# A change to a kernel

A Trainium2 kernel in raw Bass. Each change is traced through the code before it is run; then its result is given, and at the end why.

## The inputs

From the reference program:

~~~python
kernel_name = 'mk_macaron_d1_jaxref_r2_a18db4'
~~~

The reference program's inputs, by name, type and shape:

~~~text
L0_attn_x: float32 [8, 1024, 512]
L0_attn_Wq: float32 [256, 512]
L0_attn_Wk: float32 [256, 512]
L0_attn_Wv: float32 [512, 512]
L0_attn_Wog: float32 [512, 512]
L0_attn_Wi: float32 [8, 512]
L0_attn_bi: float32 [8]
L0_attn_Wf: float32 [8, 512]
L0_attn_bf: float32 [8]
L0_attn_ln_w: float32 [512]
L0_attn_ln_b: float32 [512]
L0_attn_Wout: float32 [512, 512]
L0_ffn_U1: float32 [512, 128]
L0_ffn_V1: float32 [128, 2048]
L0_ffn_b1: float32 [2048]
L0_ffn_U2: float32 [2048, 128]
L0_ffn_V2: float32 [128, 512]
L0_ffn_b2: float32 [512]
~~~

## The kernel

This version passes the check below. Parts that the changes do not touch are left out, as marked.

~~~python
from contextlib import ExitStack
import concourse.bass as bass
from concourse import mybir
P = 128
F32 = mybir.dt.float32
F32R = mybir.dt.float32r
ALU = mybir.AluOpType
ACT = mybir.ActivationFunctionType
LN_EPS = 1e-5
CELL_EPS = 1e-6
CAP = 15.0
class At:
    def __init__(self, pair, offset):
        self.pair, self.offset = pair, offset
    def __add__(self, k):
        return At(self.pair, self.offset + k)
    @property
    def parity(self):
        return self.offset % 2
    def count(self, per_step, more=0):
        return self.pair * (2 * per_step) + (self.offset * per_step + more)
    def turn(self):
        return self.pair + self.offset // 2
def as_f32(ap):
    return ap.bitcast(F32)
class Handover:
# ... lines 27 to 42 left out
    def deviation(self, nc, pool):
        pool.wait_ge(self.moments, 4)
        nc.gpsimd.tensor_tensor(self.veps[:, :], self.mv[:, :, 1], self.eps[:, :], ALU.add).then_inc(self.veps_done, 1)
        pool.wait_ge(self.veps_done, 1)
        nc.gpsimd.tensor_tensor(self.rstd[:, :], self.veps[:, :], self.half[:, :], ALU.pow).then_inc(self.rstd_done, 1)
class Staging:
# ... lines 49 to 51 left out
    def __init__(self, nc, slots, sources, order, halved, sem):
        self.nc, self.slots, self.sources, self.halved = nc, slots, sources, halved
        self.place = {}
        self.parts = [(k, slice(a, min(a + self.WIDTH, sources[k].shape[1]))) for k, a in order]
        self.loaded = [sem(f"part_loaded{i}") for i in range(self.SLOTS)]
        self.rounded, self.split = sem("part_rounded"), sem("part_split")
    def first_of(self, k):
        return [m for m, _ in self.parts].index(k)
    def behind(self, k, column=None):
        column = self.sources[k].shape[1] - 1 if column is None else column
        return self.parts.index((k, next(c for m, c in self.parts if m == k and c.start <= column < c.stop))) + 1
    def slot(self, i):
        cols = self.parts[i][1]
        return self.slots[:, i % self.SLOTS, 0:cols.stop - cols.start]
    def load(self, act, i):
        k, cols = self.parts[i]
        if i >= self.SLOTS:
            act.wait_ge(self.split, i - self.SLOTS + 1)
        act.dma_start(self.slot(i), self.sources[k][:, cols]).then_inc(self.loaded[i % self.SLOTS], 16)
    def high(self, act, i):
        k, cols = self.parts[i]
        act.wait_ge(self.loaded[i % self.SLOTS], 16 * (i // self.SLOTS + 1))
        self.nc.scalar.activation(self.place[k][0][:, cols], self.slot(i), ACT.Copy, scale=0.5 if k in self.halved else 1.0)\
            .then_inc(self.rounded, 1)
        if i + self.AHEAD < len(self.parts):
            self.load(act, i + self.AHEAD)
    def low(self, dve, i):
        k, cols = self.parts[i]
        dve.wait_ge(self.rounded, i + 1)
        self.nc.vector.scalar_tensor_tensor(self.place[k][1][:, cols], self.slot(i), 0.5 if k in self.halved else 1.0,
                                            as_f32(self.place[k][0][:, cols]), ALU.mult, ALU.subtract).then_inc(self.split, 1)
def ffn_phase(nc, name, x_in, x_out, weights, staging, this, following, next_view, beside, stored, stored_before, at_act_end):
    T, D = x_in.shape
    TOK = 512
    TILES = TOK // P
    KD = D // P
    FT = staging.sources[f"{name} V1"].shape[1] // P
# ... lines 89 to 100 stand in the diff
        def sb(label, shape, dt=F32):
# ... lines 102 to 125 stand in the diff
        turned, xt_hi_done, xt_lo_done = sem("turned"), sem("xt_hi_done"), sem("xt_lo_done")
        p_done, p_hi_done, p_lo_done = sem("p_done"), sem("p_hi_done"), sem("p_lo_done")
        h_done, gelu_done, h_hi_done, h_lo_done = sem("h_done"), sem("gelu_done"), sem("h_hi_done"), sem("h_lo_done")
        h_used, q_hi_done, q_lo_done = sem("h_used"), sem("q_hi_done"), sem("q_lo_done")
        o_done, y_done = sem("o_done"), sem("y_done")
        (u1_hi, u1_lo), (v1_hi, v1_lo), (u2_hi, u2_lo), (v2_hi, v2_lo) = (staging.place[f"{name} {k}"] for k in ("U1", "V1", "U2", "V2"))
# ... lines 132 to 138 stand in the diff
        block = ctx.enter_context(nc.Block())
        def steps(eng, front, step):
            front(At(0, 0))
            step(At(0, 0), 0, True, True, True)
            step(At(0, 1), 1, False, True, True)
            with eng.Fori(0, NB // 2 - 2) as pair:
                for u in (2, 3):
                    step(At(pair, u), None, False, True, True)
            step(At(0, NB - 2), NB - 2, False, True, False)
            step(At(0, NB - 1), NB - 1, False, False, False)
        @block.sync
        def _(sp):
            def part(n, view):
                i = n.pair * 2 + n.offset
                return view[bass.ds(i, 1)].rearrange("a p j d -> (a p) j d")
            def load(n):
                sp.dma_start(x_slot[n.parity][:, :, :], part(n, src)).then_inc(loaded[n.parity], 16)
            def load_behind(n):
                sp.wait_ge(xn_done, n.count(TILES, TILES))
                sp.wait_ge(xb_done, n.count(TILES, TILES))
                load(n + 2)
            def store(n):
                sp.wait_ge(y_done, n.count(TILES, TILES))
                sp.dma_start(part(n, dst), y_out[:, :, :]).then_inc(stored, 16)
            load(At(0, 1))
            if stored_before is not None:
                sp.wait_ge(*stored_before)
            load_behind(At(0, 0))
            if split_here:
                for to, source in weights["late_rows"]:
                    sp.dma_start(to, source).then_inc(weights["late_loaded"], 16)
            load_behind(At(0, 1))
            with sp.Fori(0, NB // 2 - 2) as pair:
                for u in range(2):
                    store(At(pair, u))
                    load_behind(At(pair, u + 2))
            if following is not None:
                sp.wait_ge(xn_done, (NB - 1) * TILES)
                sp.wait_ge(xb_done, (NB - 1) * TILES)
                sp.wait_ge(stored, 16 * (NB - 4))
                following.load(sp, next_view)
            for n in range(NB - 4, NB):
                store(At(0, n))
            if following is None:
# ... lines 183 to 220 stand in the diff
                if split_here:
# ... lines 222 to 247 stand in the diff
        def _(dve):
            def tile_stats(n, j):
                if j == 0:
                    dve.wait_ge(loaded[n.parity], (n.turn() + n.parity) * 16)
                nc.vector.bn_stats(stats[:, j], x_slot[n.parity][:, j]).then_inc(stats_raw, 1)
            def tile_moments(j):
                nc.vector.bn_aggr(mv[:, j], stats[:, j]).then_inc(stats_done, 1)
            def tile_norm(n, j):
                if j == 0:
                    dve.wait_ge(rstd_done, (n + -1).count(1, 1))
# ... lines 258 to 277 stand in the diff
                                            ALU.subtract, ALU.mult).then_inc(xn_done, 1)
# ... lines 279 to 285 stand in the diff
                    staging.low(dve, 1)
                next_statistics(n, 1)
                p_evac(n)
                if split_here:
# ... lines 290 to 331 stand in the diff
            def product(out, w_hi, w_lo, m_hi, m_lo, start, stop):
# ... lines 333 to 408 stand in the diff
    H = 8
    DK, DV = 32, D // H
    DV1 = DV + 1
    C = P
    TOK = 2 * C
    KD = D // P
    G = 2
    HG = H // G
    NS = T // TOK
    GATES = 40
    ROWS = 72
    QK_SCALE = float(DK) ** -0.5
    assert seq == 4 * TOK and NS % 2 == 0 and NS >= 4 and D == 512
    src = x_in.rearrange("(n c p) d -> n p c d", p=P, c=2)
    dst = x_out.rearrange("(n c p) d -> n p c d", p=P, c=2)
    with ExitStack() as ctx:
        def sb(label, shape, dt=F32):
            return ctx.enter_context(nc.sbuf_tensor(f"cell_{label}", shape, dt))
        def sem(label):
            return ctx.enter_context(nc.semaphore(f"cell_{label}"))
        def psum(label, shape):
            return ctx.enter_context(nc.psum_tensor(f"cell_{label}", shape, F32))
        staging.place["out"] = (sb("out_hi", [P, KD * D], F32R), sb("out_lo", [P, KD * D], F32R))
        w = staging.place
        ogw, ogb = sb("ogw", [P, 2, D]), sb("ogb", [P, 2, D])
        wt = sb("wt", [P, G, 2, HG * C])
        a = sb("a", [P, G, HG * C])
        sel_shapes = [weights[f"{k}_source"].shape for k in ("sel_head", "sel_part")]
        raw_sel_head = wt[0:GATES, 0].rearrange("p c n -> p (c n)")[:, 0:sel_shapes[0][1]]
        raw_sel_part = wt[0:GATES, 1].rearrange("p c n -> p (c n)")[:, 0:sel_shapes[1][1]]
        sel_head, sel_part = (sb(f"sel{i}", shape, F32R) for i, shape in enumerate(sel_shapes))
        x_ln = this.x[:, :, :].rearrange("p (u c) d -> p u c d", u=2)
        x_res, y_out = weights["out_buffer"][:, 0:2], weights["out_buffer"][:, 2:4]
        xt_hi, xt_lo = sb("xt_hi", [P, KD, TOK], F32R), sb("xt_lo", [P, KD, TOK], F32R)
        stats, mv, veps, rstd = sb("stats", [P, 2, 6]), sb("mv", [P, 2, 2]), sb("veps", [P, 2]), sb("rstd", [P, 2])
        q_s = sb("q_s", [P, G, TOK])
        q_hi, q_lo = sb("q_hi", [P, G, TOK], F32R), sb("q_lo", [P, G, TOK], F32R)
        q_bd_hi, q_bd_lo = sb("q_bd_hi", [P, G, 2, HG, C], F32R), sb("q_bd_lo", [P, G, 2, HG, C], F32R)
        q_d = sb("q_d", [P, 2, G, TOK])
        k_t = sb("k_t", [P, G, TOK])
        k_hi, k_lo = sb("k_hi", [P, 2, G, TOK], F32R), sb("k_lo", [P, 2, G, TOK], F32R)
# ... lines 450 to 452 left out
        gate = sb("gate", [H, 2, TOK])
        m_run = sb("m_run", [H, TOK + 1])
        log_f, d_sum = sb("log_f", [H, TOK]), sb("d_sum", [H, TOK])
        zeros = sb("zeros", [H, C])
        rows = sb("rows", [96, TOK])
        d_split = sb("d_split", [GATES, 2, TOK], F32R)
# ... lines 459 to 461 left out
        e_d = sb("e_d", [P, 2, G, TOK])
# ... lines 463 to 467 left out
        hot_hi, hot_lo = sb("hot_hi", [P, KD, C], F32R), sb("hot_lo", [P, KD, C], F32R)
        keep_m, keep_c = sb("keep_m", [H, 1]), sb("keep_c", [P, 1])
        wb = [psum(f"wb{i}", [P, 512]) for i in range(2)]
        gb = psum("gb", [P, 512])
        d_bc = psum("d_bc", [P, HG, TOK])
        s_b = psum("s_b", [P, 512])
        n_b = psum("n_b", [P, G, 512])
# ... lines 475 to 478 left out
        names = """sel_loaded sel_rounded made stats_raw stats_done veps_done rstd_done xn_done turned xt_hi_done xt_lo_done
            gates_done tanh_done chain keep_m_done rows_turned cols_done e_cols_done exp_d_mm e_d_done
            q_mm q_done q_hi_done q_lo_done k_mm k_done k_hi_done k_lo_done v_mm v_done og_mm og_tanh_done og_done ogw_done kt_mm k_w_done q_d_done
            d_bc_done e_done wt_done s_done a_done n_done den_step h_done c_done keep_c_done keep_c_turned bd_done
            h_stats_raw h_stats_done h_veps_done h_rstd_done h_norm_done h_scaled_done ho_done
            hot_mm hot_hi_done hot_lo_done y_mm y_done res_loaded q_bd_done"""
        S = {k: sem(k) for k in names.split()}
# ... lines 486 to 488 left out
        OUT_PARTS = range(staging.first_of("out"), staging.behind("out"))
        NEXT_PARTS = range(staging.first_of("ffn2 U1"), staging.behind("ffn2 V2"))
        mask, head_mask = weights["mask"], weights["head_mask"]
        ident, minus_half = weights["ident"], weights["minus_half"]
# ... lines 493 to 503 left out
        def _(sp):
            def part(n, view):
                return view[bass.ds(n.pair * 2 + n.offset, 1)].rearrange("a p c d -> (a p) c d")
            def load_ln(n):
                sp.dma_start(x_ln[:, n.parity], part(n, src)).then_inc(ln_loaded[n.parity], 16)
            def load_res(n):
                sp.dma_start(x_res[:, :, :], part(n, src)).then_inc(S["res_loaded"], 16)
            def step(n, res, ln):
# ... lines 512 to 514 left out
                sp.wait_ge(S["y_done"], n.count(2, 2))
                sp.dma_start(part(n, dst), y_out[:, :, :]).then_inc(stored, 16)
# ... lines 517 to 534 left out
        def _(pool):
# ... lines 536 to 539 left out
            nc.gpsimd.memset(as_f32(d_split[:, :, :]), 0.0).then_inc(S["made"], 1)
# ... lines 541 to 544 left out
            def x_rstd(n):
                pool.wait_ge(S["stats_done"], (n + -2).count(2, 2))
                nc.gpsimd.tensor_tensor(veps[:, :], mv[:, :, 1], weights["ln_eps"][:, 0:2], ALU.add).then_inc(S["veps_done"], 1)
# ... lines 548 to 555 left out
            def spread(n, c):
                if c == 1 and n.parity == 1:
                    pool.wait_ge(S["keep_c_done"], n.turn() + 1)
# ... lines 559 to 563 left out
            def h_rstd_of(n, c):
                pool.wait_ge(S["h_stats_done"], n.count(2, c + 1))
                nc.gpsimd.tensor_tensor(h_veps[:, :], h_mv[:, 1:2], weights["cell_eps"][:, 0:1], ALU.add).then_inc(S["h_veps_done"], 1)
                pool.wait_ge(S["h_veps_done"], n.count(2, c + 1))
                nc.gpsimd.tensor_tensor(h_rstd[:, :], h_veps[:, :], minus_half[:, 0:1], ALU.pow).then_inc(S["h_rstd_done"], 1)
            def front(n):
                out_gate(n, 0, first=True)
                out_gate(n, 1, first=True)
# ... lines 572 to 586 left out
        def _(act):
            def selectors():
                act.wait_ge(S["sel_loaded"], 32)
                nc.scalar.activation(sel_head[:, :], raw_sel_head[:, :], ACT.Copy).then_inc(S["sel_rounded"], 1)
                nc.scalar.activation(sel_part[:, :], raw_sel_part[:, :], ACT.Copy).then_inc(S["sel_rounded"], 1)
            def turn(n, first=False):
                if not first:
                    act.wait_ge(S["og_mm"], n.count(2))
                for b in range(2):
                    act.wait_ge(S["turned"], n.count(2, b + 1))
                    nc.scalar.activation(xt_hi[:, 2 * b:2 * b + 2], xt_bank(b), ACT.Copy).then_inc(S["xt_hi_done"], 1)
# ... lines 598 to 603 left out
            def q_evac(n):
                act.wait_ge(S["q_mm"], n.count(1, 1))
                nc.scalar.activation(q_s[:, :], wb[0][:, :], ACT.Copy, scale=QK_SCALE).then_inc(S["q_done"], 1)
            def q_round(n):
                act.wait_ge(S["q_done"], n.count(1, 1))
                act.wait_ge(S["q_bd_done"], n.count(2 * HG))
                nc.scalar.activation(q_hi[:, :, :], q_s[:, :, :], ACT.Copy).then_inc(S["q_hi_done"], 1)
            def q_spread(n):
                act.wait_ge(S["q_hi_done"], n.count(1, 1))
# ... lines 613 to 616 left out
            def q_spread_low(n, heads):
                act.wait_ge(S["q_lo_done"], n.count(1, 1))
# ... lines 619 to 621 left out
            def k_evac(n):
                act.wait_ge(S["k_mm"], n.count(1, 1))
                nc.scalar.activation(k_hi[:, n.parity], wb[1][:, :], ACT.Copy).then_inc(S["k_hi_done"], 1)
                nc.scalar.activation(k_t[:, :, :], wb[1][:, :], ACT.Copy).then_inc(S["k_done"], 1)
# ... lines 626 to 633 left out
            def og_finish(n, c):
                act.wait_ge(S["og_tanh_done"], n.count(2, c + 1))
                nc.scalar.activation(og[:, :], og[:, :], ACT.Copy, scale=0.5, bias=0.5).then_inc(S["og_done"], 1)
            def e_cols(n):
                act.wait_ge(S["cols_done"], n.count(1, 1))
                nc.scalar.activation(e_last[:, :, :], cols[:, n.parity, :, 64:72], ACT.Exp).then_inc(S["e_cols_done"], 1)
                nc.scalar.activation(e_m[:, n.parity], cols[:, n.parity, :, 32:40], ACT.Exp, scale=-1.0).then_inc(S["e_cols_done"], 1)
            def e_d_evac(n):
                act.wait_ge(S["exp_d_mm"], n.count(1, 1))
                nc.scalar.activation(e_d[:, n.parity], wb[0][:, :], ACT.Exp).then_inc(S["e_d_done"], 1)
# ... lines 644 to 646 left out
            def hot_evac(n, c):
                act.wait_ge(S["hot_mm"], n.count(2, c + 1))
                nc.scalar.activation(hot_hi[:, :, :], wb[c][:, :], ACT.Copy).then_inc(S["hot_hi_done"], 1)
            def front(n):
                turn(n, first=True)
                act.wait_ge(weights["late_loaded"], 16 * weights["LATE"])
                gate_tanh(n)
                selectors()
                q_evac(n)
                q_round(n)
                k_evac(n)
                act.wait_ge(S["made"], MADE)
                v_evac(n, 0)
                e_cols(n)
                og_evac(n, 0)
                og_finish(n, 0)
                e_d_evac(n)
                q_spread(n)
                v_evac(n, 1)
                turn(n + 1)
                og_evac(n, 1)
                og_finish(n, 1)
                gate_tanh(n + 1)
                q_spread_low(n, range(HG))
                for i in OUT_PARTS[0:2]:
                    staging.high(act, i)
# ... lines 673 to 716 left out
        def _(dve):
            def x_stats(n):
                dve.wait_ge(ln_loaded[n.parity], n.turn() * 16)
                for j in range(2):
                    nc.vector.bn_stats(stats[:, j], x_ln[:, n.parity, j]).then_inc(S["stats_raw"], 1)
                dve.wait_ge(S["stats_raw"], (n + -2).count(2, 2))
# ... lines 723 to 725 left out
            def x_norm(n):
                dve.wait_ge(S["rstd_done"], (n + -2).count(1, 1))
                for j in range(2):
                    nc.vector.tensor_scalar(x_ln[:, n.parity, j], x_ln[:, n.parity, j], mv[:, j, 0:1], rstd[:, j:j + 1],
                                            ALU.subtract, ALU.mult).then_inc(S["xn_done"], 1)
            def turn(n):
                for b in range(2):
                    dve.wait_ge(S["xt_hi_done"], n.count(2, b + 1))
                    ks = slice(2 * b, 2 * b + 2)
                    nc.vector.tensor_tensor(xt_lo[:, ks], xt_bank(b), as_f32(xt_hi[:, ks]), ALU.subtract)\
                        .then_inc(S["xt_lo_done"], 1)
            def gate_chain(n):
# ... lines 738 to 745 left out
                if n.parity == 0:
                    link(nc.vector.tensor_scalar(m_run[:, 0:1], m_run[:, TOK:TOK + 1], keep_m[:, 0:1], None, ALU.mult))
                    nc.vector.tensor_scalar(keep_m[:, :], keep_m[:, :], -1.0, 1.0, ALU.mult, ALU.add).then_inc(S["keep_m_done"], 1)
                    dve.wait_ge(S["keep_m_done"], n.turn() + 1)
# ... lines 750 to 760 left out
                for c in range(2):
                    t = slice(c * C, (c + 1) * C)
                    last = (c + 1) * C - 1
# ... lines 764 to 772 left out
            def q_low(n):
                dve.wait_ge(S["q_hi_done"], n.count(1, 1))
                nc.vector.tensor_tensor(q_lo[:, :, :], q_s[:, :, :], as_f32(q_hi[:, :, :]), ALU.subtract).then_inc(S["q_lo_done"], 1)
# ... lines 776 to 787 left out
            def q_decayed(n):
                dve.wait_ge(S["e_d_done"], n.count(1, 1))
                dve.wait_ge(S["q_done"], n.count(1, 1))
                nc.vector.tensor_tensor(q_d[:, n.parity], q_s[:, :], e_d[:, n.parity], ALU.mult).then_inc(S["q_d_done"], 1)
            def exponents(n, g):
                dve.wait_ge(S["d_bc_done"], n.count(2, g + 1))
                dve.wait_ge(S["cols_done"], n.count(1, 1))
                for c in range(2):
                    for j in range(HG):
                        r = g * HG + j
                        last = nc.vector.scalar_tensor_tensor(wt[:, g, c, j * C:(j + 1) * C], d_bc[:, j, c * C:(c + 1) * C],
                                                              cols[:, n.parity, c, r:r + 1], mask[:, :], ALU.add, ALU.min)
                    last.then_inc(S["e_done"], 1)
# ... lines 801 to 804 left out
            def normalise(n, c):
# ... lines 806 to 814 left out
                nc.vector.tensor_scalar(den[:, :, :], den[:, :, :], CELL_EPS, None, ALU.add).then_inc(S["den_step"], 1)
# ... lines 816 to 821 left out
            def update_state(n, c):
                for g in range(G):
                    last = (c + 1) * C - 1
                    nc.vector.scalar_tensor_tensor(state[:, g], state[:, g], e_d[:, n.parity, g, last:last + 1],
                                                   n_b[:, g, new_part], ALU.mult, ALU.add).then_inc(S["c_done"], 1)
            def keep_state(n):
                if n.parity == 1:
                    dve.wait_ge(S["c_done"], n.count(4, 4))
                    nc.vector.tensor_scalar(keep_c[:, :], keep_c[:, :], -1.0, 1.0, ALU.mult, ALU.add).then_inc(S["keep_c_turned"], 1)
                    dve.wait_ge(S["keep_c_turned"], n.turn() + 1)
# ... lines 832 to 838 left out
            def gated(n, c):
# ... lines 840 to 846 left out
                nc.vector.tensor_tensor(ho[:, :], h[:, :], ogb[:, c], ALU.add).then_inc(S["ho_done"], 1)
# ... lines 848 to 851 left out
            def residual(n, c):
                if c == 0:
                    dve.wait_ge(S["res_loaded"], n.count(16, 16))
                    dve.wait_ge(stored, n.count(16))
                dve.wait_ge(S["y_mm"], n.count(2, c + 1))
                nc.vector.tensor_tensor(y_out[:, c], wb[c][:, :], x_res[:, c], ALU.add).then_inc(S["y_done"], 1)
            def first_norm(n):
                for j in range(2):
                    r = 2 * n.offset + j
                    nc.vector.tensor_scalar(x_ln[:, n.parity, j], x_ln[:, n.parity, j], this.mv[:, r, 0:1], this.rstd[:, r:r + 1],
                                            ALU.subtract, ALU.mult).then_inc(S["xn_done"], 1)
            def front(n):
                first_norm(n)
                turn(n)
                first_norm(n + 1)
                dve.wait_ge(S["made"], MADE)
                gate_chain(n)
                q_low(n)
                k_low(n)
                cols_evac(n)
                k_weighted(n)
                q_decayed(n)
                turn(n + 1)
# ... lines 875 to 942 left out
        def _(pe):
            def product(out, pairs):
                for i, (w_hi, w_lo, m_hi, m_lo) in enumerate(pairs):
                    nc.tensor.matmul(out, w_hi, m_hi, start=(i == 0), stop=False)
                    nc.tensor.matmul(out, w_lo, m_hi, start=False, stop=False)
                    last = nc.tensor.matmul(out, w_hi, m_lo, start=False, stop=(i == len(pairs) - 1))
                return last
            def turn(n):
                pe.wait_ge(S["xn_done"], n.count(2, 2))
                for b in range(2):
                    for k in (2 * b, 2 * b + 1):
                        for j in range(2):
                            last = nc.tensor.transpose(d_bc[:, k, j * P:(j + 1) * P],
                                                       x_ln[:, n.parity, j, k * P:(k + 1) * P], ident[:, :])
                    last.then_inc(S["turned"], 1)
# ... lines 958 to 963 left out
            def qk_part(bank, n, base):
                for g in range(G):
                    at = [slice(k * 2 * G * P + base + g * P, k * 2 * G * P + base + (g + 1) * P) for k in range(KD)]
                    last = product(bank[:, g * TOK:(g + 1) * TOK],
# ... lines 968 to 982 left out
            def turn_rows(n):
                pe.wait_ge(S["chain"], n.count(CHAIN, CHAIN))
                for c in range(2):
                    last = nc.tensor.transpose(gb[:, 256 + c * ROWS:256 + (c + 1) * ROWS], rows[0:ROWS, c * C:(c + 1) * C],
                                               ident[0:ROWS, 0:ROWS])
                last.then_inc(S["rows_turned"], 1)
            def turn_k(n):
                pe.wait_ge(S["k_done"], n.count(1, 1))
                pe.wait_ge(S["v_done"], n.count(2, 1))
                for c in range(2):
                    for g in range(G):
                        last = nc.tensor.transpose(wb[0][:, c * 256 + g * P:c * 256 + (g + 1) * P],
                                                   k_t[:, g, c * C:(c + 1) * C], ident[:, :])
                last.then_inc(S["kt_mm"], 1)
            def spread_d(n):
                pe.wait_ge(S["k_w_done"], n.count(2, 2))
                for g in range(G):
                    last = nc.tensor.matmul(wb[0][:, g * TOK:(g + 1) * TOK], sel_part[:, g * P:(g + 1) * P],
                                            d_split[:, n.parity], start=True, stop=True)
                last.then_inc(S["exp_d_mm"], 1)
            def broadcast_d(n, g):
                pe.wait_ge(S["e_done"], n.count(4, 2 * g))
                for j in range(HG):
                    r = g * HG + j
                    last = nc.tensor.matmul(d_bc[:, j], sel_head[:, r * P:(r + 1) * P], d_split[:, n.parity], start=True, stop=True)
# ... lines 1008 to 1026 left out
            def state_product(n, c):
                for g in range(G):
                    for j in range(HG):
                        r = g * HG + j
                        last = nc.tensor.matmul(n_b[j * DK:(j + 1) * DK, g, new_part],
# ... lines 1032 to 1034 left out
            def turn_h(n, c):
                pe.wait_ge(S["ho_done"], n.count(2, c + 1))
                for k in range(KD):
                    last = nc.tensor.transpose(wb[c][:, k * P:(k + 1) * P], ho[:, k * P:(k + 1) * P], ident[:, :])
# ... lines 1039 to 1043 left out
            def front(n):
                turn(n)
                gates(n)
                q_proj(n)
                k_proj(n)
                pe.wait_ge(S["q_done"], n.count(1, 1))
                v_proj(n, 0)
                turn_rows(n)
                turn_k(n)
                pe.wait_ge(S["k_lo_done"], 1)
                og_proj(n, 0)
                pe.wait_ge(S["sel_rounded"], 2)
                spread_d(n)
                pe.wait_ge(S["og_tanh_done"], n.count(2, 1))
                v_proj(n, 1)
                og_proj(n, 1)
                turn(n + 1)
                gates(n + 1)
                pe.wait_ge(S["e_d_done"], 1)
                pe.wait_ge(S["v_done"], 2)
# ... lines 1064 to 1118 left out
def macaron_kernel(nc, x, wqk, wvo, wgate, wout, gate_bias, ln_w, ln_b, u1, v1, b1, u2, v2, b2,
# ... lines 1120 to 1125 left out
    with ExitStack() as ctx:
        def sb(label, shape, dt=F32):
            return ctx.enter_context(nc.sbuf_tensor(label, shape, dt))
        def sem(label):
            return ctx.enter_context(nc.semaphore(label))
# ... lines 1131 to 1138 left out
        staging = Staging(nc, sb("staging", [P, Staging.SLOTS, WIDTH]), sources, order, ("ffn1 V2", "ffn2 V2"), sem)
# ... lines 1140 to 1151 left out
        for k, (_, shape) in (rows | early).items():
# ... lines 1153 to 1169 left out
        with nc.Block() as block:
            @block.sync
            def _(sp):
                to_ffn1.load(sp, ffn_view(x0))
            @block.gpsimd
            def _(pool):
# ... lines 1176 to 1183 left out
            def _(act):
# ... lines 1185 to 1190 left out
            def _(dve):
# ... lines 1192 to 1196 left out
        NB, NS = Bs * seq // 512, Bs * seq // 256
        cell_view = x1[0:4 * P].rearrange("(n p) d -> p n d", p=P)
        with ExitStack() as first:
            for k, d in ffn_parts.items():
                staging.place[f"ffn1 {k}"] = tuple(first.enter_context(nc.sbuf_tensor(f"{k}_{part}", [P, d.shape[1]], F32R))
# ... lines 1202 to 1207 left out
def kernel(**inputs):
# ... lines 1209 to 1213 left out
    D = x.shape[2]
    NH, PARTS, F_ROW, I_ROW, GATES = 8, 128, 0, 32, 40
    def tiles(m):
# ... lines 1217 to 1255 left out
~~~

## The check

Each version is built for the chip and then run in the instruction-level simulator with its race detector on. The run must end, and the outputs must be finite and agree with the reference within bounds. A version can fail by a data race, a semaphore race, a deadlock, NaN or inf, wrong values, a read of memory that it has not written, or a refusal by the build. The simulator fills memory that was never written with NaN and refuses most reads of bytes that still belong to an earlier tile.

## Change 1, to the kernel above

~~~diff
--- before.py
+++ after.py
@@ -89,12 +89,14 @@
     NB = T // TOK
     RING = 4
     LAG = 3
-    NORM_AT = 5
-    TURN_AT = (10, 12, 13, 15)
-    STATS_AT = (9, 10, 11, 13)
-    P_BEFORE = 13
-    O_AT = (2, 3, 5, 6)
-    assert NB % 2 == 0 and NB >= 6 and FT == 16 and KD == 4 and TURN_AT[-1] == FT - 1
+    TURN_AT = (2, 4, 6, 9)
+    TURN_BANK = (0, 1, 0, 0)
+    P_AT = (6, 8, 10, 12)
+    O_AT = (7, 9, 11, 13)
+    Q_HI_AT, Q_LO_AT = 2, 3
+    STATS_AT = (4, 5, 7, 8)
+    NORM_AT = (11, 12, 14, 15)
+    assert NB % 2 == 0 and NB >= 6 and FT == 16 and KD == 4
     src = x_in.rearrange("(n p j) d -> n p j d", p=P, j=TILES)
     dst = x_out.rearrange("(n p j) d -> n p j d", p=P, j=TILES)
     with ExitStack() as ctx:
@@ -102,24 +104,24 @@
             return ctx.enter_context(nc.sbuf_tensor(f"{name}_{label}", shape, dt))
         def sem(label):
             return ctx.enter_context(nc.semaphore(f"{name}_{label}"))
+        def psum(label):
+            return ctx.enter_context(nc.psum_tensor(f"{name}_{label}", [P, 512], F32))
         x_slot = (this.x, sb("x_odd", [P, TILES, D]))
         xb = sb("xb", [P, 2, TILES, D])
         xn = sb("xn", [P, TILES, D])
         xt_hi = sb("xt_hi", [P, KD, TOK], F32R)
         xt_lo = sb("xt_lo", [P, KD, TOK], F32R)
         y_out = weights["out_buffer"]
-        p_hi, p_lo = sb("p_hi", [P, TOK], F32R), sb("p_lo", [P, TOK], F32R)
+        p_hi, p_lo = sb("p_hi", [P, 2, TOK], F32R), sb("p_lo", [P, 2, TOK], F32R)
         q_hi, q_lo = sb("q_hi", [P, TOK], F32R), sb("q_lo", [P, TOK], F32R)
-        h = sb("h", [P, RING, TOK])
         h_hi, h_lo = sb("h_hi", [P, RING, TOK], F32R), sb("h_lo", [P, RING, TOK], F32R)
         stats = sb("stats", [P, TILES, 6])
         mv = sb("mv", [P, TILES, 2])
         veps = sb("veps", [P, TILES])
         rstd = sb("rstd", [P, TILES])
-        to_bank = [ctx.enter_context(nc.psum_tensor(f"{name}_to{i}", [P, 512], F32)) for i in range(2)]
-        p_bank = ctx.enter_context(nc.psum_tensor(f"{name}_pb", [P, TOK], F32))
-        q_bank = ctx.enter_context(nc.psum_tensor(f"{name}_qb", [P, TOK], F32))
-        h_bank = [ctx.enter_context(nc.psum_tensor(f"{name}_hb{i}", [P, TOK], F32)) for i in range(RING)]
+        to_bank = [psum(f"to{i}") for i in range(2)]
+        pq_bank = [psum(f"pq{i}") for i in range(2)]
+        h_bank = [psum(f"hb{i}") for i in range(RING)]
         loaded = [sem("loaded0"), sem("loaded1")]
         stats_raw, stats_done, veps_done, rstd_done = sem("stats_raw"), sem("stats_done"), sem("veps_done"), sem("rstd_done")
         xn_done, xb_done = sem("xn_done"), sem("xb_done")
@@ -132,7 +134,7 @@
         split_here = beside is not None
         FIRST_PARTS = 3
         OWN_AT = [(0, 0), (0, 2), (0, 3), (0, 5), (0, 7), (0, 9), (0, 11)]
-        BESIDE_AT = [(1, 0), (1, 3), (1, 12), (NB - 2, 0), (NB - 2, 3), (NB - 2, 9), (NB - 2, 12),
+        BESIDE_AT = [(1, 0), (1, 10), (1, 14), (NB - 2, 0), (NB - 2, 7), (NB - 2, 10), (NB - 2, 14),
                      (NB - 1, 1), (NB - 1, 3), (NB - 1, 6), (NB - 1, 8), (NB - 1, 10), (NB - 1, 12)]
         beside_from = staging.first_of(beside) if split_here else None
         b1, b2_half, minus_half, ident = weights["b1"], weights["b2_half"], weights["minus_half"], weights["ident"]
@@ -183,38 +185,48 @@
                 sp.wait_ge(stored, 16 * NB)
         @block.gpsimd
         def _(pool):
-            def front(n, first=False):
+            def deviation(n):
                 pool.wait_ge(stats_done, (n + -1).count(TILES, TILES))
                 nc.gpsimd.tensor_tensor(veps[:, :], mv[:, :, 1], weights["ln_eps"][:, 0:TILES], ALU.add).then_inc(veps_done, 1)
                 pool.wait_ge(veps_done, (n + -1).count(1, 1))
                 nc.gpsimd.tensor_tensor(rstd[:, :], veps[:, :], minus_half[:, 0:TILES], ALU.pow).then_inc(rstd_done, 1)
-                if not first:
-                    pool.wait_ge(y_done, (n + -1).count(TILES))
-                with_bias(n)
-            def with_bias(n):
-                for j in range(TILES):
+            def with_bias(n, tiles, fresh=False):
+                for j in tiles:
+                    if not fresh:
+                        pool.wait_ge(y_done, (n + -2).count(TILES, j + 1))
                     nc.gpsimd.tensor_tensor(xb[:, n.parity, j], x_slot[n.parity][:, j], b2_half[:, :], ALU.add)\
                         .then_inc(xb_done, 1)
-            with_bias(At(0, 0))
-            front(At(0, 1), first=True)
-            with pool.Fori(0, NB // 2 - 1) as pair:
+            def both(n):
+                with_bias(n, (0, 1))
+                deviation(n + 1)
+                with_bias(n, (2, 3))
+            with_bias(At(0, 0), range(TILES), fresh=True)
+            deviation(At(0, 1))
+            with_bias(At(0, 1), range(TILES), fresh=True)
+            deviation(At(0, 2))
+            with pool.Fori(0, NB // 2 - 2) as pair:
                 for u in (2, 3):
-                    front(At(pair, u))
+                    both(At(pair, u))
+            both(At(0, NB - 2))
+            with_bias(At(0, NB - 1), range(TILES))
             if following is not None:
                 following.deviation(nc, pool)
         @block.scalar
         def _(act):
-            def turn(n, k):
+            def turn(n, k, bank):
                 act.wait_ge(turned, n.count(KD, k + 1))
-                nc.scalar.activation(xt_hi[:, k], to_bank[k % 2][:, :], ACT.Copy).then_inc(xt_hi_done, 1)
+                nc.scalar.activation(xt_hi[:, k], to_bank[bank][:, :], ACT.Copy).then_inc(xt_hi_done, 1)
             def p_evac(n):
                 act.wait_ge(p_done, n.count(1, 1))
-                nc.scalar.activation(p_hi[:, :], p_bank[:, :], ACT.Copy).then_inc(p_hi_done, 1)
+                nc.scalar.activation(p_hi[:, n.parity], pq_bank[n.parity][:, :], ACT.Copy).then_inc(p_hi_done, 1)
+            def q_evac(n):
+                act.wait_ge(h_used, n.count(FT, FT))
+                nc.scalar.activation(q_hi[:, :], pq_bank[n.parity][:, :], ACT.Copy).then_inc(q_hi_done, 1)
             def front(n):
                 if split_here:
                     staging.high(act, 0)
                 for t in range(KD):
-                    turn(n, t)
+                    turn(n, t, t % 2)
                 if split_here:
                     staging.high(act, 1)
                 p_evac(n)
@@ -222,26 +234,26 @@
                     staging.high(act, 2)
             def step(n, number, first, ahead, stats_ahead):
                 for j in range(FT):
+                    bank = h_bank[j % RING]
                     act.wait_ge(h_done, n.count(FT, j + 1))
-                    if j >= RING:
-                        act.wait_ge(h_lo_done, n.count(FT, j + 1 - RING))
-                    nc.scalar.activation(h[:, j % RING], h_bank[j % RING][:, :], ACT.Gelu_apprx_tanh, bias=b1[:, j:j + 1])\
-                        .then_inc(gelu_done, 1)
+                    nc.scalar.activation(bank[:, :], bank[:, :], ACT.Gelu_apprx_tanh, bias=b1[:, j:j + 1]).then_inc(gelu_done, 1)
                     act.wait_ge(gelu_done, n.count(FT, j + 1))
-                    if j >= RING:
+                    if not first or j >= RING:
                         act.wait_ge(h_used, n.count(FT, j + 1 - RING))
-                    nc.scalar.activation(h_hi[:, j % RING], h[:, j % RING], ACT.Copy).then_inc(h_hi_done, 1)
-                    if ahead and j - 1 in TURN_AT:
-                        turn(n + 1, TURN_AT.index(j - 1))
+                    nc.scalar.activation(h_hi[:, j % RING], bank[:, :], ACT.Copy).then_inc(h_hi_done, 1)
+                    if ahead and j in TURN_AT:
+                        k = TURN_AT.index(j)
+                        turn(n + 1, k, TURN_BANK[k])
+                    if not first and j == Q_HI_AT:
+                        q_evac(n + -1)
+                    if ahead and j == P_AT[-1]:
+                        p_evac(n + 1)
                     if split_here and (number, j) in OWN_AT:
                         staging.high(act, FIRST_PARTS + OWN_AT.index((number, j)))
                     if split_here and (number, j) in BESIDE_AT:
                         staging.high(act, beside_from + BESIDE_AT.index((number, j)))
-                if ahead:
-                    turn(n + 1, KD - 1)
-                    p_evac(n + 1)
-                act.wait_ge(h_used, n.count(FT, FT))
-                nc.scalar.activation(q_hi[:, :], q_bank[:, :], ACT.Copy).then_inc(q_hi_done, 1)
+                if not ahead:
+                    q_evac(n)
             steps(act, front, step)
             at_act_end()
         @block.vector
@@ -258,20 +270,28 @@
                     dve.wait_ge(turned, n.count(KD))
                 nc.vector.tensor_scalar(xn[:, j], x_slot[n.parity][:, j], mv[:, j, 0:1], rstd[:, j:j + 1],
                                         ALU.subtract, ALU.mult).then_inc(xn_done, 1)
-            def turn(n, k):
+            def turn(n, k, bank):
                 dve.wait_ge(xt_hi_done, n.count(KD, k + 1))
-                nc.vector.tensor_tensor(xt_lo[:, k], to_bank[k % 2][:, :], as_f32(xt_hi[:, k]), ALU.subtract)\
+                nc.vector.tensor_tensor(xt_lo[:, k], to_bank[bank][:, :], as_f32(xt_hi[:, k]), ALU.subtract)\
                     .then_inc(xt_lo_done, 1)
             def p_evac(n):
                 dve.wait_ge(p_hi_done, n.count(1, 1))
-                nc.vector.tensor_tensor(p_lo[:, :], p_bank[:, :], as_f32(p_hi[:, :]), ALU.subtract).then_inc(p_lo_done, 1)
-            def residual(n, j):
+                nc.vector.tensor_tensor(p_lo[:, n.parity], pq_bank[n.parity][:, :], as_f32(p_hi[:, n.parity]), ALU.subtract)\
+                    .then_inc(p_lo_done, 1)
+            def q_evac(n):
+                dve.wait_ge(q_hi_done, n.count(1, 1))
+                nc.vector.tensor_tensor(q_lo[:, :], pq_bank[n.parity][:, :], as_f32(q_hi[:, :]), ALU.subtract).then_inc(q_lo_done, 1)
+            def residual(n, j, bank):
                 if j == 0:
                     dve.wait_ge(xb_done, n.count(TILES, TILES))
                     dve.wait_ge(stored, n.count(16))
                 dve.wait_ge(o_done, n.count(TILES, j + 1))
-                nc.vector.tensor_tensor(y_out[:, j], to_bank[j % 2][:, :], xb[:, n.parity, j], ALU.add)\
+                nc.vector.tensor_tensor(y_out[:, j], to_bank[bank][:, :], xb[:, n.parity, j], ALU.add)\
                     .then_inc(y_done, 1)
+            def next_statistics(n, j):
+                tile_stats(n + 1, j)
+                dve.wait_ge(stats_raw, j + 1)
+                tile_moments(j)
             def front(n):
                 for j in range(TILES):
                     nc.vector.tensor_scalar(xn[:, j], this.x[:, j], this.mv[:, j, 0:1], this.rstd[:, j:j + 1],
@@ -279,7 +299,7 @@
                 if split_here:
                     staging.low(dve, 0)
                 for t in range(KD):
-                    turn(n, t)
+                    turn(n, t, t % 2)
                     if t == 1:
                         next_statistics(n, 0)
                 if split_here:
@@ -290,42 +310,41 @@
                     staging.low(dve, 2)
                 next_statistics(n, 2)
                 next_statistics(n, 3)
-            def next_statistics(n, j):
-                tile_stats(n + 1, j)
-                dve.wait_ge(stats_raw, j + 1)
-                tile_moments(j)
+                for j in range(TILES):
+                    tile_norm(n + 1, j)
             def step(n, number, first, ahead, stats_ahead):
                 for j in range(FT):
                     moments_of = STATS_AT.index(j - 1) if stats_ahead and j - 1 in STATS_AT else None
                     if moments_of is not None:
                         dve.wait_ge(stats_raw, (n + 1).count(TILES, moments_of + 1))
                     dve.wait_ge(h_hi_done, n.count(FT, j + 1))
-                    nc.vector.tensor_tensor(h_lo[:, j % RING], h[:, j % RING], as_f32(h_hi[:, j % RING]), ALU.subtract)\
+                    nc.vector.tensor_tensor(h_lo[:, j % RING], h_bank[j % RING][:, :], as_f32(h_hi[:, j % RING]), ALU.subtract)\
                         .then_inc(h_lo_done, 1)
                     if moments_of is not None:
                         tile_moments(moments_of)
+                    if ahead and j in TURN_AT:
+                        k = TURN_AT.index(j)
+                        turn(n + 1, k, TURN_BANK[k])
+                    if not first and j == Q_LO_AT:
+                        q_evac(n + -1)
+                    if not first and j in O_AT:
+                        residual(n + -1, O_AT.index(j), 1)
                     if stats_ahead and j in STATS_AT:
                         tile_stats(n + 2, STATS_AT.index(j))
-                    if ahead and 0 <= j - NORM_AT < TILES:
-                        tile_norm(n + 1, j - NORM_AT)
-                    if ahead and j - 1 in TURN_AT:
-                        turn(n + 1, TURN_AT.index(j - 1))
-                    if not first and j in O_AT:
-                        residual(n + -1, O_AT.index(j))
+                    if ahead and j == P_AT[-1]:
+                        p_evac(n + 1)
+                    if stats_ahead and j in NORM_AT:
+                        tile_norm(n + 2, NORM_AT.index(j))
                     if split_here and (number, j) in OWN_AT:
                         staging.low(dve, FIRST_PARTS + OWN_AT.index((number, j)))
                     if split_here and (number, j) in BESIDE_AT:
                         staging.low(dve, beside_from + BESIDE_AT.index((number, j)))
                     if not ahead and following is not None and j == 7:
                         following.statistics(nc, dve)
-                if ahead:
-                    turn(n + 1, KD - 1)
-                    p_evac(n + 1)
-                dve.wait_ge(q_hi_done, n.count(1, 1))
-                nc.vector.tensor_tensor(q_lo[:, :], q_bank[:, :], as_f32(q_hi[:, :]), ALU.subtract).then_inc(q_lo_done, 1)
                 if not ahead:
+                    q_evac(n)
                     for j in range(TILES):
-                        residual(n, j)
+                        residual(n, j, j % 2)
             steps(dve, front, step)
         @block.tensor
         def _(pe):
@@ -333,76 +352,83 @@
                 nc.tensor.matmul(out, w_hi, m_hi, start=start, stop=False)
                 nc.tensor.matmul(out, w_lo, m_hi, start=False, stop=False)
                 return nc.tensor.matmul(out, w_hi, m_lo, start=False, stop=stop)
-            def turn(n, k, first=False):
-                if k == 0:
-                    pe.wait_ge(xn_done, n.count(TILES, TILES))
-                    if not first:
-                        pe.wait_ge(y_done, (n + -1).count(TILES))
-                if k >= 2:
-                    pe.wait_ge(xt_lo_done, n.count(KD, k - 1))
+            def turn(n, k, bank):
+                pe.wait_ge(xn_done, n.count(TILES, TILES))
                 for j in range(TILES):
-                    last = nc.tensor.transpose(to_bank[k % 2][:, j * P:(j + 1) * P], xn[:, j, k * P:(k + 1) * P], ident[:, :])
+                    last = nc.tensor.transpose(to_bank[bank][:, j * P:(j + 1) * P], xn[:, j, k * P:(k + 1) * P], ident[:, :])
                 last.then_inc(turned, 1)
-            def p_product(n):
-                pe.wait_ge(p_lo_done, n.count(1))
-                for k in range(KD):
-                    pe.wait_ge(xt_lo_done, n.count(KD, k + 1))
-                    last = product(p_bank[:, :], u1_hi[:, k * P:(k + 1) * P], u1_lo[:, k * P:(k + 1) * P],
-                                   xt_hi[:, k], xt_lo[:, k], k == 0, k == KD - 1)
-                last.then_inc(p_done, 1)
-            def h_product(n, j):
+            def p_chunk(n, k):
+                pe.wait_ge(xt_lo_done, n.count(KD, k + 1))
+                last = product(pq_bank[n.parity][:, :], u1_hi[:, k * P:(k + 1) * P], u1_lo[:, k * P:(k + 1) * P],
+                               xt_hi[:, k], xt_lo[:, k], k == 0, k == KD - 1)
+                if k == KD - 1:
+                    last.then_inc(p_done, 1)
+            def h_product(n, j, first):
                 if j == 0:
                     pe.wait_ge(p_lo_done, n.count(1, 1))
-                if j >= RING:
-                    pe.wait_ge(gelu_done, n.count(FT, j + 1 - RING))
+                if not first or j >= RING:
+                    pe.wait_ge(h_lo_done, n.count(FT, j + 1 - RING))
                 f = slice(j * P, (j + 1) * P)
-                product(h_bank[j % RING][:, :], v1_hi[:, f], v1_lo[:, f], p_hi[:, :], p_lo[:, :], True, True)\
+                product(h_bank[j % RING][:, :], v1_hi[:, f], v1_lo[:, f], p_hi[:, n.parity], p_lo[:, n.parity], True, True)\
                     .then_inc(h_done, 1)
             def q_product(n, j):
-                if j == 0:
-                    pe.wait_ge(q_lo_done, n.count(1))
                 pe.wait_ge(h_lo_done, n.count(FT, j + 1))
                 r = slice(j * P, (j + 1) * P)
-                last = product(q_bank[:, :], u2_hi[:, r], u2_lo[:, r], h_hi[:, j % RING], h_lo[:, j % RING],
+                last = product(pq_bank[n.parity][:, :], u2_hi[:, r], u2_lo[:, r], h_hi[:, j % RING], h_lo[:, j % RING],
                                j == 0, j == FT - 1)
                 last.then_inc(h_used, 1)
-            def o_product(n, j, behind_turn):
-                if j == 0:
-                    pe.wait_ge(q_lo_done, n.count(1, 1))
-                if j < 2 and behind_turn:
-                    pe.wait_ge(xt_lo_done, (n + 1).count(KD, KD - 1 + j))
-                else:
-                    pe.wait_ge(y_done, n.count(TILES, j - 1))
+            def o_product(n, j, bank):
                 t = slice(j * P, (j + 1) * P)
-                product(to_bank[j % 2][:, :], q_hi[:, t], q_lo[:, t], v2_hi[:, :], v2_lo[:, :], True, True)\
+                product(to_bank[bank][:, :], q_hi[:, t], q_lo[:, t], v2_hi[:, :], v2_lo[:, :], True, True)\
                     .then_inc(o_done, 1)
             def front(n):
                 for k in range(KD):
-                    turn(n, k, first=True)
+                    if k >= 2:
+                        pe.wait_ge(xt_lo_done, n.count(KD, k - 1))
+                    turn(n, k, k % 2)
                 if split_here:
                     pe.wait_ge(staging.split, 1)
-                p_product(n)
+                for k in range(KD):
+                    p_chunk(n, k)
             def step(n, number, first, ahead, stats_ahead):
-                for j in range(FT + LAG):
-                    if split_here and first and j < FT:
+                for j in range(FT):
+                    if split_here and first:
                         pe.wait_ge(staging.split, staging.behind(f"{name} V1", j * P))
-                    if j < FT:
-                        h_product(n, j)
-                    if ahead and j - LAG == P_BEFORE:
-                        p_product(n + 1)
-                    if split_here and number == 1 and j in O_AT:
-                        pe.wait_ge(staging.split, staging.behind(f"{name} V2"))
+                    h_product(n, j, first)
+                    if ahead and j in TURN_AT:
+                        k = TURN_AT.index(j)
+                        pe.wait_ge(xt_lo_done, (n + 1).count(KD, k - (1 if k == KD - 1 else 2)) if k >= 2 else (n + 1).count(KD))
+                        if k == 1 and not first:
+                            pe.wait_ge(y_done, (n + -1).count(TILES))
+                        turn(n + 1, k, TURN_BANK[k])
+                    if j >= LAG:
+                        if split_here and first:
+                            pe.wait_ge(staging.split, staging.behind(f"{name} U2", (j - LAG) * P))
+                        q_product(n, j - LAG)
+                    elif not first:
+                        q_product(n + -1, FT - LAG + j)
+                    if ahead and j in P_AT:
+                        k = P_AT.index(j)
+                        if k == 0 and not first:
+                            pe.wait_ge(q_lo_done, n.count(1))
+                        p_chunk(n + 1, k)
                     if not first and j in O_AT:
-                        o_product(n + -1, O_AT.index(j), True)
-                    if split_here and first and j >= LAG:
-                        pe.wait_ge(staging.split, staging.behind(f"{name} U2", (j - LAG) * P))
-                    if j >= LAG:
-                        q_product(n, j - LAG)
-                    if ahead and j in TURN_AT:
-                        turn(n + 1, TURN_AT.index(j))
+                        i = O_AT.index(j)
+                        if split_here and number == 1 and i == 0:
+                            pe.wait_ge(staging.split, staging.behind(f"{name} V2"))
+                        if i == 0:
+                            pe.wait_ge(q_lo_done, n.count(1))
+                            if ahead:
+                                pe.wait_ge(xt_lo_done, (n + 1).count(KD, 2))
+                        pe.wait_ge(y_done, (n + -1).count(TILES, i))
+                        o_product(n + -1, i, 1)
                 if not ahead:
-                    for j in range(TILES):
-                        o_product(n, j, False)
+                    for j in range(FT - LAG, FT):
+                        q_product(n, j)
+                    pe.wait_ge(q_lo_done, n.count(1, 1))
+                    for i in range(TILES):
+                        pe.wait_ge(y_done, n.count(TILES, i - 1 if i else 0))
+                        o_product(n, i, i % 2)
             steps(pe, front, step)
 def mlstm_phase(nc, x_in, x_out, seq, weights, staging, this, following, next_view, stored, stored_before, at_act_end):
     T, D = x_in.shape
~~~

### Trace

1. Hunks in order.
- Schedule constants: TURN_AT (2,4,6,9), TURN_BANK (0,1,0,0), P_AT, O_AT, Q_HI_AT, Q_LO_AT, STATS_AT, NORM_AT.
- Buffers: `p_hi/p_lo` gain a parity; SBUF `h` goes; `p_bank`, `q_bank` become `pq_bank[2]`. Banks: 2+2+4 = 8.
- BESIDE_AT: new places.
- Pool: `xb` tile by tile against `y_done`; deviation one block earlier.
- Act: Gelu in place in `h_bank`; `q_evac` moves into the next step.
- DVE: turn, q_evac, residual, stats, p_evac and norm reordered; front normalises block 1.
- PE: turns, p chunks, q tail and o products interleaved across steps.

2. Space. SBUF loses `h` (4·512·4 = 8 KiB) and gains 2·2 KiB for the `p` pair. PSUM takes eight 2 KiB banks, the whole of it. That fits if no other PSUM tensor is live; the printed code shows none here.

3. Operand rules. Gelu reads and writes fp32 PSUM on ScalarE, which is legal. `h_lo` reads one PSUM input and one SBUF input on VectorE, so the two-PSUM-input trap does not arise. The Pool touches SBUF only.

4. h_bank ring. PE h(n,j) waits `h_lo_done >= n.count(FT, j+1-RING)`. For n=1, j=0 this is 16-3 = 13, so h_lo of (0,12), bank 0, is finished. h_lo follows h_hi, which follows the Gelu, so every reader of the bank is closed. In the first step j<4 needs no wait. Act's overwrite of `h_hi` waits `h_used >= 16n+j-3`, meaning q(n,j-4) is done; DVE's `h_lo` write follows through h_hi_done. Closed.

5. Is the q tail live under that ring? Step n, j=0: PE issues h(n,0), then q(n-1,13), which waits h_lo 16(n-1)+14. Act at (n,0) needs h_used 16n-3, that is q(n-1,12), issued at step n-1, j=15. At (n,1) it needs q(n-1,13), issued at j=0. (n,3) needs q(n-1,15), issued at j=2. No cycle.

6. q_evac. Act at j=2 of step n waits `h_used >= 16n`; q(n-1,15) is issued by PE at j=2, before which come h(n,2) and the turn k=0. That turn waits `xn_done` (n+1) and `xt_lo_done >= (n+1)·4`. Act's order at j=2 is Gelu, h_hi, `turn(n+1,0)`, then q_evac; PE's is h, turn, q. Consistent. DVE at j=2 runs h_lo, turn; at j=3 h_lo, q_evac. `q_hi` rewritten by q_evac(n-1): its last readers are the o products of n-2, in step n-1 at j=13. Act's wait on h_used 16n follows q(n-1,15), issued after those in PE order, and matmuls complete in program order. DVE's q_lo is behind q_hi_done. Closed.

7. pq_bank parity. p(n+1) goes to pq[(n+1)%2], which held q(n-1), read by q_evac(n-1). PE at j=6 waits `q_lo_done >= n`, which is q_evac of blocks up to n-1. Closed. In the first step (n=0) pq[1] is fresh. q(n,0) at step n, j=3 writes pq[n%2], which held p(n): PE waited `p_lo_done >= n+1` at h j=0. Closed. While p(n+1) accumulates, q(n) is in the other bank; each opens with its own start. Good.

8. p_hi parity. p_evac(n+1) at j=12 writes p_hi[(n+1)%2], last read by h products of n-1. Act waits p_done of n+1, which is later in PE order than those. Closed.

9. to_bank. Turn k=0, bank 0, at j=2: bank 0's last users are the turns k=2,3 of the previous block; `xt_lo_done >= 4(n+1)` covers them. Turn k=1, bank 1, at j=4: bank 1 was last used by o products of n-2, `y_done >= (n-1).count(4)` = 4(n-1), meaning residuals through n-2. For n=1 that is 0, and bank 1 then held only front's k=1,3, covered by xt_lo. Turn k=2, bank 0, j=6: waits 4(n+1)+0 for k-2 … `count(KD,0)` is 4(n+1): `count(per_step, more)` adds more, so k=2 gives more=0.

10. Is that enough for k=2? Bank 0 holds the transposed k=0 of block n+1, read by Act's xt_hi and DVE's xt_lo. The release is xt_lo_done = 4(n+1)+1. But the printed expression is `(n + 1).count(KD, k - (1 if k == KD - 1 else 2)) if k >= 2`: k=2 gives more 0, value 4(n+1), already satisfied at k=0. In front the matching wait is `n.count(KD, k - 1)` for k>=2, where k=2 gives 1, the release of k=0. So this wait is one short by itself. Does another wait lie between PE's turn k=0 at j=2 and k=2 at j=6? PE h(n,6) waits h_lo_done >= 16n+3, h_lo of (n,2). q(n,j-3): at j=5, q(n,2) waits h_lo >= 16n+3. DVE order at j=2: h_lo, then `turn(n+1,0)`. So h_lo(n,2) finished precedes xt_lo(k=0). At j=6, q(n,3) comes after the turn in PE order. So before turn k=2, PE has seen only h_lo(n,2), not h_lo(n,3) that would follow the turn. p_chunk at j=6 is later also.

11. Other waits up to j=6: `xn_done`, for block n+1, was met in the previous step. `y_done` at j=4, k=1: residuals of n-2, old. Apart from that turn, j=4 and j=5 have only h and q; the `q_lo_done` wait comes at j=6 in the `P_AT` branch, after the turn. `staging.split` waits exist only in the first step or number 1, and are about weights; in the first step, `behind` V1 for j=6 orders after some low, and lows come after DVE's (0,2) turn: OWN_AT (0,2) runs after the turn in DVE's j=2. That may cover n=0, but not middle steps.

12. Does Act order it? PE's h(n,6) waits h_lo(n,2), which is behind h_hi(n,2); Act's xt_hi k=0 comes after h_hi(n,2). So even Act's read of bank 0 has no wait towards PE's turn k=2. 

13. Middle trip, n=2: PE turn(3,2) writes to_bank[0] after xt_lo_done >= 12, the value met by block 2's turns. DVE's xt_lo(3,0) makes 13. The only ordering known is h_lo(2,2) → turn. DVE issues xt_lo(3,0) after h_lo(2,2) and after xt_hi_done. Nothing forbids PE's write while the DVE reads bank 0. In time, PE runs h, q products between; timing may keep it apart, but the race detector goes by order. The PSUM page says the hardware does not arbitrate and software must guard by bank.

14. k=3 at j=9: more = 3-1 = 2... value 4(n+1)+2, whereas bank 0 holds k=2, whose release is 4(n+1)+3. The pattern repeats. Before j=9: p chunk k=0 at j=6 waits 4(n+1)+1, chunk 1 at j=8 waits +2; O_AT 7 waits +2. h(n,9) waits h_lo(n,5); q(n,5) at j=8 waits h_lo(n,5), 16n+6. DVE's turn k=2 comes after h_lo(n,6). So k=3 is uncovered as well.

15. Does the argument convention rescue this? In step 9 the expression is applied to `(n + 1)`; `count` is pair·2·4 + offset·4 + more, so the base is 4(n+1), all of block n. DVE's `turn(n,k)` waits xt_hi `count(KD, k+1)`, confirming that k+1 marks chunk k complete. So k=2 needs 1 and k=3 needs 3 with these banks. The short counts stand.

16. Remaining places. O_AT in bank 1: at j=7 waits +2, xt_lo of k=1, correct; later ones wait the previous residual. `xn` overwritten at j=11 in step n for n+2: `tile_norm` waits `turned` n.count(KD) for its argument, all four turns of n+1. `xb` for n+2 waits y_done of n. In-place stats and mv: STATS_AT 4..8 moments at 5..9, with norm at 11 onward and mv of the preceding block consumed at j=15. These look closed.

17. Weighing: two waits ahead of turns k=2 and k=3 into bank 0 are one lower than the last reader's increment, and no transitive order through h_lo, y_done or q_lo covers them. The detector should report PE's transpose write against the VectorE or ScalarE read of `to_bank[0]`. No deadlock was found. The forecast is a data race on PSUM bank 0, in the first steps where split waits do not shield it.

Verdict before the run: it fails with a data race (chance of passing: 6 in 100).

### Result

The version failed with a data race.

~~~text
PsumBankConflict: PSUM bank conflict (core 0): PE WRITE(ffn1_to0) and the earlier Activation READ(ffn1_to0) both use PSUM bank 0, partitions 0-31, and nothing orders them: the earlier instruction is Activation instruction #24 and engine PE is only synchronized with Activation instructions through #23.
Prior Instruction I-328 : ACT Activation wait:S[ffn1_turned]>=5 out=[dt.float32r@ffn1_xt_hi_set:[[2048, 128], [1, 512]]] in=[dt.float32@ffn1_to0_set:[[512, 128], [1, 512]], 0, 1, 0] func=ActivationFunctionType.Copy  update:S[ffn1_xt_hi_done]++1
Current Instruction I-1751 :  PE Matmult wait:S[ffn1_xn_done]>=8 out=[dt.float32@ffn1_to0_set:[[512, 128], [1, 128]]] in=[dt.float32@w_ident_set:[[128, 128], [1, 128]], dt.float32@ffn1_xn_set+256:[[2048, 128], [1, 128]]] start_tensor_calc=True stop_tensor_calc=True is_transpose=True tile_size=(128, 128) tile_position=(0, 0) 
~~~

## Trying a fix

Steps 10 and 14 found this. PE I-1751 reads `ffn1_xn_set+256`, so it is turn k=2; its printed wait is `ffn1_xn_done` >=8. Activation I-328, #24, waits `ffn1_turned` >=5: block 1, k=0. The repair must wait for `xt_lo_done` 5 and 7 instead of 4 and 6.

~~~diff
--- before.py
+++ after.py
@@ -398,5 +398,5 @@
                     if ahead and j in TURN_AT:
                         k = TURN_AT.index(j)
-                        pe.wait_ge(xt_lo_done, (n + 1).count(KD, k - (1 if k == KD - 1 else 2)) if k >= 2 else (n + 1).count(KD))
+                        pe.wait_ge(xt_lo_done, (n + 1).count(KD, k - (0 if k == KD - 1 else 1)) if k >= 2 else (n + 1).count(KD))
                         if k == 1 and not first:
                             pe.wait_ge(y_done, (n + -1).count(TILES))
~~~

Turn k=2 now waits for `xt_lo` of k=0, and turn k=3 for that of k=2, each the last reader of bank 0. No cycle is added: DVE supplies those counts at j=2 and j=6, from turns PE issued at the same j, ahead of its waits at j=6 and j=9. No space changes. The remaining risk is a second fault in the reordered schedule or the left-out lines; the printed counts for `pq_bank`, `xn` and `xb` recount as closed. Chance of passing: 88 in 100.

The patched version passed the check.

The run confirms that the two raised waits order the transposes behind the last readers of bank 0, and the check found no other fault; the patched version was not run on a chip. The patch cures the fault. It raises k=2 and k=3 together, so the run tests neither alone. It keeps the new schedule and gives up only the unsafe overlap. The printed code shows no further place to mend.

## Why change 1 failed

The deciding rule is that a transpose may overwrite a bank only after the last reader of the tile that bank held before, and chunk m is released at index plus one. The message itself states the need for order. Before the change, the banks alternated, so `pe.wait_ge(xt_lo_done, n.count(KD, k - 1))` named the release of chunk k-2, the previous tile in that bank. A chip is exposed to a collision or overwritten data if the accesses overlap.

The trace in hindsight. The real cause was reached before the run. Steps 10 and 12 decided it, and step 14's second short count recounts correctly; no run reported it separately, and the patched version mends it too.

Step 9 is false where it says "For n=1 that is 0, and bank 1 then held only front's k=1,3". The schedule's first step, n=0, had already put turn(1,1) there; `xt_lo_done >= 8` covers it. Step 9 also names "the turns k=2,3 of the previous block" as bank 0's last users. For n=0 that is false of k=3, because the front puts k=3 in bank 1; the wait still covers both.

Step 11 is false where it says that "lows come after DVE's (0,2) turn": the front's three lows and the one at (0, 0) come before it. Its guess, "That may cover n=0", rested on the left-out staging width. The message settles it: the `staging.split` waits did not order the pair in the first step.

To carry over. When a change reassigns PSUM banks among pipelined tiles, recompute each wait from the previous user of that same bank. Where that user's last reader raises the counter once per tile, its release is its index plus one, on top of the block's base.
